# A change to a kernel

A Trainium2 kernel in raw Bass. Each change is traced through the code before it is run; then its result is given, and at the end why.

## The kernel

This version passes the check below. Parts that the changes do not touch are left out, as marked.

~~~python
from contextlib import ExitStack
import concourse.bass as bass
from concourse import mybir
F32 = mybir.dt.float32
BF16 = mybir.dt.bfloat16
I32 = mybir.dt.int32
ALU = mybir.AluOpType
ACT = mybir.ActivationFunctionType
AX = mybir.AxisListType
P = 128
B = 8
D = 128
H = 16
HG = 4
NG = H // HG
NEG = -1.0e30
EPS = 1e-5
def build_program(nc, x, itype, ilang, exp_wi, exp_wo, sh_wi, sh_wo, gate_vecs, gate_w1, gate_w2,
                  wq, wk, wv, wo, bo, ad_w1, ad_b1, ad_w2, ad_b2, ad_gamma, ad_beta,
                  ln1_w, c_attn, c_proj, ln2_w, router_w, moe_w1, moe_w2, out):
    NT, E, _ = gate_vecs.shape[0], exp_wi.shape[0], 0
    NS, FS = sh_wi.shape[0], sh_wi.shape[2]
    FC = FS // P
    A = ad_w1.shape[2]
    NE = router_w.shape[1]
    MC = moe_w1.shape[1] // NE // P
    DH1 = wq.shape[1] // H
    DH2 = D // H
    NCH = wq.shape[1] // P
    GB = 4
    GT = GB * P
    with ExitStack() as ctx:
        def sb(name, shape, dt=F32):
            return ctx.enter_context(nc.sbuf_tensor(name, shape, dt))
        def sem(name):
            return ctx.enter_context(nc.semaphore(name))
        bank = [ctx.enter_context(nc.psum_tensor(f"bank{i}", [P, 512], F32)) for i in range(8)]
# ... lines 38 to 59 left out
        cp_s = sb("cp_s", [P, D])
        rw_s = sb("rw_s", [P, NE])
# ... lines 62 to 65 left out
        ident = sb("ident", [P, P])
# ... lines 67 to 69 left out
        headmask = sb("headmask", [P, H])
# ... lines 71 to 97 left out
        negmax = [[sb(f"negmax{t}_{i}", [P, H]) for i in range(2)] for t in range(2)]
        rowsum = [[sb(f"rowsum{t}_{i}", [P, H]) for i in range(2)] for t in range(2)]
        rinv = [[sb(f"rinv{t}_{i}", [P, H]) for i in range(2)] for t in range(2)]
        probT = [[sb(f"probT{t}_{i}", [P, HG, P]) for i in range(2)] for t in range(2)]
        oT1 = sb("oT1", [P, NCH, P])
        x2T = sb("x2T", [P, P])
        x2b = sb("x2b", [P, D])
        hA = sb("hA", [A, P])
        x3, xn, xg, yn, y_s, u2, zn, z_s = (eT[:, i] for i in range(B))
        u_all, acc, zT = sT[:, 0], sT[:, 1], sT[:, 2]
        stat = sb("stat", [P, 3, 6])
        mv = sb("mv", [P, 3, 2])
        veps = sb("veps", [P, 3])
        rstd = sb("rstd", [P, 3])
        yT = sb("yT", [P, P])
        qk2 = [sb(f"qk2_{i}", [P, 2, P]) for i in range(2)]
        k2 = [ew[i][:, :].rearrange("p (h k) -> p h k", h=H) for i in range(2)]
        v2 = [sb(f"v2_{i}", [P, H * (P + DH2)]) for i in range(2)]
        oT2 = sb("oT2", [P, P])
        lg = sb("lg", [P, B, NE])
        r_a = sb("r_a", [P, B, NE])
        r_b = sb("r_b", [P, B, NE])
        r_c = sb("r_c", [P, B, NE])
        r_m = sb("r_m", [P, B])
        oh1 = sb("oh1", [P, B, NE])
        oh2 = sb("oh2", [P, B, NE])
        wtok = sb("wtok", [P, B, NE])
        hM = [xTw[:, i // 2, (i % 2) * GB:(i % 2 + 1) * GB, :].rearrange("p b t -> p (b t)") for i in range(4)]
        ld_idx, ld_bc, ld_x, ld_xb = sem("ld_idx"), sem("ld_bc"), sem("ld_x"), sem("ld_xb")
        ld_share = [sem(f"ld_share{i}") for i in range(NS)]
        ld_exp = [sem(f"ld_exp{i}") for i in range(3)]
        ld_gate, ld_qkv, ld_wo, ld_ffn, ld_moe = sem("ld_gate"), sem("ld_qkv"), sem("ld_wo"), sem("ld_ffn"), sem("ld_moe")
        ld_ad = [sem(f"ld_ad{i}") for i in range(2)]
        stored = sem("stored")
        id_done, const_done, pad_done, xbo_done = sem("id_done"), sem("const_done"), sem("pad_done"), sem("xbo_done")
        pool_chain, dve_chain = sem("pool_chain"), sem("dve_chain")
        xT_psum, xT_done, xTw_done = sem("xT_psum"), sem("xT_done"), sem("xTw_done")
        gv_done, gv_exp = sem("gv_done"), sem("gv_exp")
        up_done, relu_act, relu_dve, down_done = sem("up_done"), sem("relu_act"), sem("relu_dve"), sem("down_done")
        shared_out, expert_out = sem("shared_out"), sem("expert_out")
        gate_mm, gate_relu, gate_q, gate_shift, gate_exp = (sem("gate_mm"), sem("gate_relu"), sem("gate_q"),
                                                            sem("gate_shift"), sem("gate_exp"))
        combined = sem("combined")
        proj_done, qv_evac, k_evac = sem("proj_done"), sem("qv_evac"), sem("k_evac")
        scores, negmax_done, exp_done, rinv_done, norm_done, pT_psum, pT_done, pv_done = (
            [sem(f"{name}{t}") for t in (1, 2)]
            for name in ("scores", "negmax_done", "exp_done", "rinv_done", "norm_done", "pT_psum", "pT_done", "pv_done"))
        oT_done, wo_done, x2_done = sem("oT_done"), sem("wo_done"), sem("x2_done")
        f1_mm, x2T_done, hA_done, x2b_done = sem("f1_mm"), sem("x2T_done"), sem("hA_done"), sem("x2b_done")
        var_done, rstd_done, y_done, yT_done = sem("var_done"), sem("rstd_done"), sem("y_done"), sem("yT_done")
        u_done, qk_done, v_done, k2_done = sem("u_done"), sem("qk_done"), sem("v_done"), sem("k2_done")
        oT2_done, b_mm, u2_done, varz_done, rstdz_done = (sem("oT2_done"), sem("b_mm"), sem("u2_done"),
                                                          sem("varz_done"), sem("rstdz_done"))
        z_done, zT_done, lg_done, acc_init = sem("z_done"), sem("zT_done"), sem("lg_done"), sem("acc_init")
        r_shift, r_exp = sem("r_shift"), sem("r_exp")
        moe_up, gelu_done, moe_down, moe_acc = sem("moe_up"), sem("gelu_done"), sem("moe_down"), sem("moe_acc")
        jobs = [("shared", 0, 0), ("shared", 0, 1), ("picked", 0), ("shared", 0, 2), ("picked", 1),
                ("picked", 2), ("picked", 3), ("shared", 1, 0), ("picked", 4), ("shared", 1, 1),
                ("picked", 5), ("shared", 1, 2), ("picked", 6), ("picked", 7)]
        uses, first_use, job_of = [FC if j[0] == "shared" else 2 for j in jobs], [], []
        for k, n in enumerate(uses):
            first_use.append(len(job_of))
            job_of += [k] * n
        n_uses = len(job_of)
        group_jobs = len(jobs) // 2
        group_uses = len(job_of) // 2
        picked_job = [k for k, j in enumerate(jobs) if j[0] == "picked"]
        b_proj, b_adapt, b_score, b_probT, b_out1, b_out2 = bank[0], bank[1], bank[2:4], bank[4:6], bank[6], bank[7]
        n_steps = B + 5
        chunks_at = {(B, "d"): (0, 1, 2, 3), (B + 1, "a"): (4,), (B + 1, "b"): (5,), (B + 1, "c"): (6,), (B + 1, "d"): (7,),
# ... lines 168 to 171 left out
        def at_step(s):
            return [e if 0 <= e < B else None for e in (s + 1, s, s - 1, s - 2, s - 3, s - 4, s - 5)]
        def hidden_bank(n):
            return bank[n % 4] if n < group_uses else (b_score[1], b_probT[1])[n % 2]
        def shared_bank(si):
            return bank[4 + si % 2] if si < NS else b_out2
        def picked_bank(b):
            return bank[6] if b < GB else b_adapt
# ... lines 180 to 186 left out
        def hidden_moe(n):
            return (b_score[0], b_probT[0], b_score[1], b_probT[1])[n % (2 if n < NE * MC else 4)]
        def relu_sem(n):
            return relu_act if n % 2 == 0 else relu_dve
        block = ctx.enter_context(nc.Block())
        @block.sync
        def _(sp):
# ... lines 194 to 200 left out
            def load_experts(b):
                t = sp.value_load(idx[0:1, b:b + 1], min_val=0, max_val=E - 2)
                if b >= 3:
                    sp.wait_ge(down_done, picked_job[b - 3] + 1)
                sp.dma_start(ewi[b % 3][:, :, :], exp_wi[bass.ds(t, 2)].rearrange("e d f -> d e f")).then_inc(ld_exp[b % 3], 16)
                sp.dma_start(ewo[b % 3][:, :, :, :],
                             exp_wo[bass.ds(t, 2)].rearrange("e (c p) d -> p e c d", p=P)).then_inc(ld_exp[b % 3], 16)
            def load_adapter(b):
                n = sp.value_load(idx[0:1, B + b:B + b + 1], min_val=0, max_val=ad_w1.shape[0] - 1)
                s = b % 2
                if b >= 2:
                    sp.wait_ge(u_done, b - 1)
                row = lambda w: w[bass.ds(n, 1), :]
                sp.dma_start(aw1[s][:, :], ad_w1[bass.ds(n, 1)].rearrange("n h a -> (n h) a")).then_inc(ld_ad[s], 16)
                sp.dma_start(aw2[s][:, :], ad_w2[bass.ds(n, 1)].rearrange("n a h -> (n a) h")).then_inc(ld_ad[s], 16)
                sp.dma_start(ab1[s][:, :], row(ad_b1).rearrange("n a -> a n")).then_inc(ld_ad[s], 16)
                sp.dma_start(ab2[s][:, :], row(ad_b2).broadcast_to([P, D])).then_inc(ld_ad[s], 16)
                sp.dma_start(agam[s][:, :], row(ad_gamma).broadcast_to([P, D])).then_inc(ld_ad[s], 16)
                sp.dma_start(abet[s][:, :], row(ad_beta).broadcast_to([P, D])).then_inc(ld_ad[s], 16)
            sp.dma_start(swi[:, 1, :], sh_wi[1]).then_inc(ld_share[1], 16)
            sp.dma_start(swo[:, 1], sh_wo[1].rearrange("(c p) d -> p c d", p=P)).then_inc(ld_share[1], 16)
# ... lines 222 to 236 left out
            load_adapter(1)
            sp.dma_start(ln1_bc[:, :], ln1_w.rearrange("(o d) -> o d", o=1).broadcast_to([P, D])).then_inc(ld_ffn, 16)
            sp.dma_start(ln2_bc[:, :], ln2_w.rearrange("(o d) -> o d", o=1).broadcast_to([P, D])).then_inc(ld_ffn, 16)
            sp.dma_start(ca_s[:, :], c_attn).then_inc(ld_ffn, 16)
            sp.dma_start(cp_s[:, :], c_proj).then_inc(ld_ffn, 16)
            sp.dma_start(rw_s[:, :], router_w).then_inc(ld_ffn, 16)
            sp.wait_ge(down_done, len(jobs))
            sp.dma_start(mw1[:, :], moe_w1).then_inc(ld_moe, 16)
# ... lines 245 to 253 left out
        def _(pool):
            g = nc.gpsimd
            steps = [0]
            def link(ins):
                steps[0] += 1
                ins.then_inc(pool_chain, 1)
                pool.wait_ge(pool_chain, steps[0])
# ... lines 261 to 263 left out
            pool.wait_ge(id_done, 1)
            g.tensor_copy(ident_bf[:, :], ident[:, :]).then_inc(const_done, 1)
            g.memset(ones[:, :], 1.0).then_inc(const_done, 1)
            g.memset(minus_half[:, :], -0.5).then_inc(const_done, 1)
            link(g.memset(causal[:, :, :], 0.0))
            g.affine_select(out=causal[:, :, :], in_=causal[:, :, :], compare_op=ALU.is_ge, fill=NEG, base=0,
                            pattern=[[0, HG], [-1, P]], channel_multiplier=1).then_inc(const_done, 1)
            link(g.memset(headmask[:, :], float(DH2) ** -0.5))
            link(g.affine_select(out=headmask[:, :], in_=headmask[:, :], compare_op=ALU.is_ge, fill=0.0, base=0,
                                 pattern=[[-DH2, H]], channel_multiplier=1))
            g.affine_select(out=headmask[:, :], in_=headmask[:, :], compare_op=ALU.is_ge, fill=0.0, base=DH2 - 1,
                            pattern=[[DH2, H]], channel_multiplier=-1).then_inc(const_done, 1)
            for e in range(NE):
                g.memset(rank[:, :, e:e + 1], float(NE - e)).then_inc(const_done, 1)
            for s in range(2):
                g.memset(k1[s][:, :, :, :], 0.0).then_inc(pad_done, 1)
# ... lines 280 to 286 left out
            def normalise(t, b, gr_):
                heads = slice(gr_ * HG, (gr_ + 1) * HG)
                part = prob[t][b % 2][:, heads, :]
                pool.wait_ge(rinv_done[t], NG * b + gr_ + 1)
                g.tensor_tensor(part, part, rinv[t][b % 2][:, heads].unsqueeze(2).broadcast_to([P, HG, P]),
                                ALU.mult).then_inc(norm_done[t], 1)
            def power(k, ready, count, done):
                pool.wait_ge(ready, count)
                g.tensor_tensor(rstd[:, k:k + 1], veps[:, k:k + 1], minus_half[:, :], ALU.pow).then_inc(done, 1)
            for step in range(n_steps):
# ... lines 297 to 310 left out
                if c2 is not None:
                    power(2, varz_done, c2 + 1, rstdz_done)
                    g.tensor_tensor(acc[:, c2, :], u2[:, :], x2[:, c2, :], ALU.add).then_inc(acc_init, 1)
        @block.tensor
        def _(pe):
            mm = nc.tensor.matmul
            pe.wait_ge(id_done, 1)
            for b in range(B):
                pe.wait_ge(ld_x if b < GB else ld_xb, 16)
                nc.tensor.transpose(bank[6 + b // GB][:, (b % GB) * P:(b % GB + 1) * P], x_all[:, b, :],
                                    ident[:, :]).then_inc(xT_psum, 1)
            def up(k):
                job = jobs[k]
# ... lines 324 to 373 left out
            def gate_in(grp):
                entries = slice(grp * GB, (grp + 1) * GB)
                pe.wait_ge(ld_gate, 32)
                pe.wait_ge(shared_out, NS * (grp + 1))
                pe.wait_ge(expert_out, GB * (grp + 1))
                pe.wait_ge(xT_done, 2)
                parts = [eT[:, entries, 0]] + [sT[:, i, entries, 0] for i in range(NS)]
                for j, part in enumerate(parts):
                    last = mm(gate_bank[grp][:, 0:GB], gw1[:, j, :], part, start=(j == 0), stop=(j == NS))
                last.then_inc(gate_mm, 1)
            def gate_out(grp):
                pe.wait_ge(gate_q, grp + 1)
                pe.wait_ge(const_done, 5 + NE)
                mm(gate_bank[grp][:, GB:GB + GB * 4], ones[:, :], gq[:, :, :], start=True, stop=True).then_inc(gate_mm, 1)
            for k in range(group_jobs):
                up(k)
# ... lines 390 to 418 left out
            def free_scores(t, m):
                if m:
                    pe.wait_ge(exp_done[t], m)
            def score1(b, g):
                free_scores(0, b * NG + g)
                pe.wait_ge(qv_evac, 4 * b + 1 + g // 2)
                pe.wait_ge(k_evac, 2 * b + 1 + g // 2)
                for c in range(2):
                    ch = 2 * g + c
                    last = mm(b_score[0][:, c * 256:(c + 1) * 256], q1[b % 2][:, ch, :],
                              k1[b % 2][:, ch, :, :], start=True, stop=True)
                last.then_inc(scores[0], 1)
            def transpose_probs(t, b, g):
                m = b * NG + g
                pe.wait_ge(norm_done[t], m + 1)
                if m:
                    pe.wait_ge(pT_done[t], m)
                for h in range(HG):
                    last = nc.tensor.transpose(b_probT[t][:, h * P:(h + 1) * P],
                                               prob[t][b % 2][:, g * HG + h, :], ident[:, :])
                last.then_inc(pT_psum[t], 1)
            def values1(b, g):
                m = b * NG + g
                if g == 0 and b:
                    pe.wait_ge(x2_done, b)
                if g == 2:
                    pe.wait_ge(oT_done, 2 * b + 1)
                pe.wait_ge(qv_evac, 4 * b + 4)
                pe.wait_ge(pT_done[0], m + 1)
                for h in range(HG):
                    head = g * HG + h
                    ch, odd = divmod(head, 2)
                    last = mm(b_out1[odd * DH1:(odd + 1) * DH1, (ch % 4) * P:(ch % 4 + 1) * P],
                              v1[b % 2][:, head * DH1:(head + 1) * DH1], probT[0][m % 2][:, h, :],
                              start=True, stop=True)
                last.then_inc(pv_done[0], 1)
            def output1(b):
                pe.wait_ge(ld_wo, 32)
                pe.wait_ge(oT_done, 2 * b + 2)
                for c in range(NCH):
                    last = mm(b_out1[:, 0:D], oT1[:, c, :], wo_s[:, c, :], start=(c == 0), stop=(c == NCH - 1))
                last.then_inc(wo_done, 1)
            def adapter_transpose(a):
                pe.wait_ge(x2_done, a + 1)
                if a:
                    pe.wait_ge(v_done, a)
                nc.tensor.transpose(b_adapt[:, 0:P], x2[:, a, :], ident[:, :]).then_inc(f1_mm, 1)
            def adapter_in(a):
                pe.wait_ge(ld_ad[a % 2], 96 * (a // 2 + 1))
                pe.wait_ge(x2T_done, a + 1)
                mm(b_adapt[0:A, 128:256], aw1[a % 2][:, :], x2T[:, :], start=True, stop=True).then_inc(f1_mm, 1)
            def adapter_out(a):
                pe.wait_ge(hA_done, a + 1)
                mm(b_adapt[:, 256:384], hA[:, :], aw2[a % 2][:, :], start=True, stop=True).then_inc(f1_mm, 1)
            def y_transpose(a):
                pe.wait_ge(y_done, a + 1)
                nc.tensor.transpose(b_adapt[:, 384:512], y_s[:, :], ident[:, :]).then_inc(f1_mm, 1)
            def project2(a):
                pe.wait_ge(ld_ffn, 80)
                pe.wait_ge(yT_done, a + 1)
                mm(b_adapt[:, 0:P], ca_s[:, 0:D], yT[:, :], start=True, stop=True)
                mm(b_adapt[:, P:2 * P], ca_s[:, D:2 * D], yT[:, :], start=True, stop=True)
                mm(b_adapt[:, 2 * P:3 * P], yT[:, :], ca_s[:, 2 * D:3 * D], start=True, stop=True).then_inc(f1_mm, 1)
            def score2(b, g):
                free_scores(1, b * NG + g)
                pe.wait_ge(k2_done, b + 1)
                mm(b_score[1][:, :], ident_bf[:, :], causal[:, :, :], start=True, stop=False)
                mm(b_score[1][:, :], qk2[b % 2][:, 0, :], k2[b % 2][:, g * HG:(g + 1) * HG, :],
                   start=False, stop=True).then_inc(scores[1], 1)
            def values2(b, g):
                m = b * NG + g
                if g == 0 and b:
                    pe.wait_ge(u2_done, b)
                pe.wait_ge(v_done, b + 1)
                pe.wait_ge(pT_done[1], m + 1)
                for h in range(HG):
                    head = g * HG + h
                    last = mm(b_out2[:, 0:P], v2[b % 2][:, head * P:(head + 1) * P], probT[1][m % 2][:, h, :],
                              start=(head == 0), stop=(head == H - 1))
                last.then_inc(pv_done[1], 1)
            def output2(b):
                pe.wait_ge(oT2_done, b + 1)
                if b:
                    pe.wait_ge(lg_done, b)
                mm(b_out2[:, 128:256], oT2[:, :], cp_s[:, :], start=True, stop=True).then_inc(b_mm, 1)
            def z_transpose(b):
                pe.wait_ge(z_done, b + 1)
                if b + 1 < B:
                    pe.wait_ge(oT2_done, b + 2)
                nc.tensor.transpose(b_out2[:, 256:384], z_s[:, :], ident[:, :]).then_inc(b_mm, 1)
            def router(b):
                pe.wait_ge(zT_done, b + 1)
                mm(b_out2[:, 384:384 + NE], zT[:, b, :], rw_s[:, :], start=True, stop=True).then_inc(b_mm, 1)
            def moe_in(n):
                g, ec = divmod(n, NE * MC)
                if n == 0:
                    pe.wait_ge(ld_moe, 32)
                    pe.wait_ge(exp_done[0], B * NG)
                    pe.wait_ge(pT_done[0], B * NG)
                if n == NE * MC:
                    pe.wait_ge(exp_done[1], B * NG)
                    pe.wait_ge(pT_done[1], B * NG)
                if ec == 0:
                    pe.wait_ge(zT_done, GB * (g + 1))
                if n >= 2:
                    pe.wait_ge(gelu_done, n - (1 if n < NE * MC + 2 else 3))
                mm(hidden_moe(n)[:, :], mw1[:, ec * P:(ec + 1) * P],
                   zT[:, g * GB:(g + 1) * GB, :], start=True, stop=True).then_inc(moe_up, 1)
            def moe_out(k):
                g, e = divmod(k, NE)
# ... lines 529 to 531 left out
                if k >= 2:
                    pe.wait_ge(moe_acc, k - 1)
                for bb in range(GB):
                    for c in range(MC):
                        last = mm(b_moe[k % 2][:, bb * P:(bb + 1) * P],
                                  hM[(MC * k + c) % 4][:, bb * P:(bb + 1) * P], mw2[:, e * MC + c, :],
                                  start=(c == 0), stop=(c == MC - 1))
# ... lines 539 to 545 left out
            def moe(step, place):
                for n in chunks_at.get((step, place), ()):
                    moe_in(n)
                for k in units_at.get((step, place), ()):
                    moe_out(k)
            for step in range(n_steps):
# ... lines 552 to 554 left out
                for g in range(NG):
# ... lines 556 to 576 left out
                    if a is not None and g == 0:
                        adapter_in(a)
                    if a is not None and g == 1:
                        adapter_out(a)
                    if c2 is not None and g:
                        values2(c2, g - 1)
                    moe(step, g)
                if c1 is not None:
                    values1(c1, NG - 1)
                if c2 is not None:
                    values2(c2, NG - 1)
                if pn is not None:
                    project(pn, 4)
                if a is not None:
                    y_transpose(a)
                if c1 is not None:
                    output1(c1)
                moe(step, "a")
                if r is not None:
                    z_transpose(r)
                if pn is not None:
                    project(pn, 5)
                moe(step, "b")
                if a is not None:
                    project2(a)
                if r is not None:
                    router(r)
                moe(step, "c")
                if c2 is not None:
                    output2(c2)
                moe(step, "d")
            for k in range(NE, 2 * NE):
                for c in range(MC):
                    moe_in(MC * k + c)
                if k > NE:
                    moe_out(k - 1)
            moe_out(2 * NE - 1)
        @block.scalar
        def _(act):
            a_ = nc.scalar.activation
            act.dma_start(idx_bc[:, :], itype.rearrange("(o b) -> o b", o=1).broadcast_to([P, B])).then_inc(ld_bc, 16)
            act.dma_start(gv[:, :, :], gate_vecs.rearrange("(o t) e -> o t e", o=1).broadcast_to([P, NT, E])).then_inc(ld_bc, 16)
            act.dma_start(bo_bc[:, :], bo.rearrange("(o d) -> o d", o=1).broadcast_to([P, D])).then_inc(ld_wo, 16)
            act.wait_ge(gv_done, 1)
            a_(gv[:, :, :], gv[:, :, :], ACT.Exp, scale=10.0).then_inc(gv_exp, 1)
            def relu(n):
                act.wait_ge(up_done, n + 1)
                if n >= 8:
                    act.wait_ge(down_done, job_of[n - 8] + 1)
                a_(hid[n % 8][:, :], hidden_bank(n)[:, :], ACT.Relu).then_inc(relu_act, 1)
            def shared_evac(k):
                _, grp, i = jobs[k]
                act.wait_ge(down_done, k + 1)
                a_(sT[:, i, grp * GB:(grp + 1) * GB, :], shared_bank(grp * NS + i)[:, :],
                   ACT.Copy).then_inc(shared_out, 1)
            def gate_relu_of(grp):
                act.wait_ge(gate_mm, 2 * grp + 1)
                if grp:
                    act.wait_ge(gate_q, grp)
                a_(gr[:, :], gate_bank[grp][:, 0:GB], ACT.Relu).then_inc(gate_relu, 1)
            def gate_exp_of(grp):
                part = slice(grp * GB, (grp + 1) * GB)
                act.wait_ge(gate_shift, grp + 1)
                a_(gl[:, part, :], gl[:, part, :], ACT.Exp).then_inc(gate_exp, 1)
            def relus(k):
                for n in range(first_use[k], first_use[k] + uses[k]):
                    if n % 2 == 0:
                        relu(n)
            def job_out(k):
                if jobs[k][0] == "shared":
                    shared_evac(k)
# ... lines 648 to 657 left out
            def exponentials(t, b, g):
                m = b * NG + g
                act.wait_ge(negmax_done[t], m + 1)
                if m >= 2 * NG:
                    act.wait_ge(pT_psum[t], m - 2 * NG + 1)
                for h in range(HG):
                    head = g * HG + h
                    last = a_(prob[t][b % 2][:, head, :], b_score[t][:, h * P:(h + 1) * P], ACT.Exp,
                              bias=negmax[t][b % 2][:, head:head + 1], accum_out=rowsum[t][b % 2][:, head:head + 1])
                last.then_inc(exp_done[t], 1)
            def evac_probs(t, b, g):
                m = b * NG + g
                act.wait_ge(pT_psum[t], m + 1)
                if m >= 2:
                    act.wait_ge(pv_done[t], m - 1)
                a_(probT[t][m % 2][:, :, :], b_probT[t][:, :], ACT.Copy).then_inc(pT_done[t], 1)
            def evac_q(b, half):
                act.wait_ge(proj_done, 6 * b + 1 + half)
                if b >= 2:
                    act.wait_ge(scores[0], NG * (b - 1))
                a_(q1[b % 2][:, 4 * half:4 * half + 4, :], b_proj[:, :], ACT.Copy,
                   scale=float(DH1) ** -0.5).then_inc(qv_evac, 1)
            def evac_v(b, half):
                act.wait_ge(proj_done, 6 * b + 5 + half)
                if b >= 2:
                    act.wait_ge(pv_done[0], NG * (b - 1))
                a_(v1[b % 2][:, half * 512:(half + 1) * 512], b_proj[:, :], ACT.Copy).then_inc(qv_evac, 1)
            def gelu(n):
                act.wait_ge(moe_up, n + 1)
                if n >= 4:
                    act.wait_ge(moe_down, (n - 4) // MC + 1)
                a_(hM[n % 4][:, :], hidden_moe(n)[:, :], ACT.Gelu).then_inc(gelu_done, 1)
            def router_exp(grp):
                part = slice(grp * GB, (grp + 1) * GB)
                act.wait_ge(r_shift, grp + 1)
                a_(r_c[:, part, :], r_a[:, part, :], ACT.Exp).then_inc(r_exp, 1)
            for j in range(6):
                if j < 2:
# ... lines 696 to 702 left out
            for step in range(n_steps):
# ... lines 704 to 706 left out
                for g in range(NG):
                    slot = NG * step + g
                    if c1 is not None:
                        evac_probs(0, c1, g)
                    if pn is not None and g < 2:
                        evac_q(pn, g)
                    if n1 is not None:
                        exponentials(0, n1, g)
                    if c2 is not None:
                        evac_probs(1, c2, g)
                    if slot in up_in_slot:
                        relus(up_in_slot[slot])
                    if slot in down_in_slot:
                        job_out(down_in_slot[slot])
                    if step == 2 and g == 0:
                        gate_exp_of(1)
                    if n2 is not None:
                        exponentials(1, n2, g)
                    if a is not None and g == 0:
                        act.wait_ge(f1_mm, 5 * a + 2)
                        a_(hA[:, :], b_adapt[0:A, 128:256], ACT.Relu, bias=ab1[a % 2][:, :]).then_inc(hA_done, 1)
                    if step == B + 1 and g == 0:
                        router_exp(0)
                    for n in chunks_at.get((step, g), ()):
                        gelu(n)
                if pn is not None:
                    evac_v(pn, 0)
                    evac_v(pn, 1)
                if a is not None:
                    act.wait_ge(f1_mm, 5 * a + 5)
                    if a >= 2:
                        act.wait_ge(scores[1], NG * (a - 1))
                    a_(qk2[a % 2][:, :, :], b_adapt[:, 0:2 * P], ACT.Copy).then_inc(qk_done, 1)
                for place in "abcd":
                    for n in chunks_at.get((step, place), ()):
                        gelu(n)
            router_exp(1)
            for n in range(NE * MC, 2 * NE * MC):
                gelu(n)
        @block.vector
        def _(dve):
            v = nc.vector
            steps = [0]
            def link(ins):
                steps[0] += 1
                ins.then_inc(dve_chain, 1)
                dve.wait_ge(dve_chain, steps[0])
            def bc(ap, n):
                return ap.unsqueeze(len(ap.shape)).broadcast_to(list(ap.shape) + [n])
            dve.wait_ge(ld_bc, 32)
            v.tensor_copy(idx_f[:, :], idx_bc[:, :])
            link(v.tensor_reduce(gvm[:, :], gv[:, :, :], AX.X, ALU.max))
            v.tensor_tensor(gv[:, :, :], gv[:, :, :], bc(gvm[:, :], E), ALU.subtract).then_inc(gv_done, 1)
            for half in range(2):
                dve.wait_ge(xT_psum, GB * (half + 1))
# ... lines 762 to 775 left out
            for j in range(2):
                v.tensor_tensor(xTw[:, j, :, :], xT[:, :, :], bc(wab[:, j, :], P), ALU.mult).then_inc(xTw_done, 1)
            def relu(n):
                dve.wait_ge(up_done, n + 1)
                if n >= 8:
                    dve.wait_ge(down_done, job_of[n - 8] + 1)
                v.tensor_scalar(hid[n % 8][:, :], hidden_bank(n)[:, :], 0.0, None, ALU.max).then_inc(relu_dve, 1)
            def gate_products(grp):
                dve.wait_ge(gate_relu, grp + 1)
                if grp:
                    dve.wait_ge(gate_mm, 2 * grp)
                v.tensor_tensor(gq[:, :, :], bc(gr[:, :], 4), gw2[:, :].unsqueeze(1).broadcast_to([P, GB, 4]),
                                ALU.mult).then_inc(gate_q, 1)
            def gate_max(grp):
                part = slice(grp * GB, (grp + 1) * GB)
                dve.wait_ge(gate_mm, 2 * grp + 2)
                logits = gate_bank[grp][:, GB:GB + GB * 4].rearrange("p (b j) -> p b j", j=4)
                link(v.tensor_reduce(gm[:, part], logits, AX.X, ALU.max))
                v.tensor_tensor(gl[:, part, :], logits, bc(gm[:, part], 4), ALU.subtract).then_inc(gate_shift, 1)
            def gate_norm(grp):
                part = slice(grp * GB, (grp + 1) * GB)
                dve.wait_ge(gate_exp, grp + 1)
                link(v.tensor_reduce(gm[:, part], gl[:, part, :], AX.X, ALU.add))
                link(v.reciprocal(gm[:, part], gm[:, part]))
                link(v.tensor_tensor(gl[:, part, :], gl[:, part, :], bc(gm[:, part], 4), ALU.mult))
            def combine(b):
                grp = b // GB
                dve.wait_ge(expert_out, GB * (grp + 1))
                dve.wait_ge(shared_out, NS * (grp + 1))
                link(v.tensor_scalar(cT[:, b, :], eT[:, b, :], gl[:, b, 0:1], None, ALU.mult))
                for i in range(NS):
                    ins = v.scalar_tensor_tensor(cT[:, b, :], sT[:, i, b, :], gl[:, b, i + 1:i + 2], cT[:, b, :],
                                                 op0=ALU.mult, op1=ALU.add)
                    if i < NS - 1:
                        link(ins)
                ins.then_inc(combined, 1)
            def relus(k):
                for n in range(first_use[k], first_use[k] + uses[k]):
                    if n % 2:
                        relu(n)
            def job_out(k):
                if jobs[k][0] == "picked":
                    b = jobs[k][1]
                    dve.wait_ge(down_done, k + 1)
                    v.tensor_copy(eT[:, b, :], picked_bank(b)[:, 0:P]).then_inc(expert_out, 1)
# ... lines 821 to 833 left out
            def rowmax(t, b, g):
                dve.wait_ge(scores[t], NG * b + g + 1)
                v.tensor_reduce(negmax[t][b % 2][:, g * HG:(g + 1) * HG],
                                b_score[t][:, :].rearrange("p (h k) -> p h k", h=HG), AX.X, ALU.max,
                                negate=True).then_inc(negmax_done[t], 1)
            def inverse(t, b, g):
                dve.wait_ge(exp_done[t], NG * b + g + 1)
                v.reciprocal(rinv[t][b % 2][:, g * HG:(g + 1) * HG],
                             rowsum[t][b % 2][:, g * HG:(g + 1) * HG]).then_inc(rinv_done[t], 1)
            def evac_k(b, half):
                dve.wait_ge(pad_done, 4)
                dve.wait_ge(proj_done, 6 * b + 3 + half)
                if b >= 2:
                    dve.wait_ge(scores[0], NG * (b - 1))
                for odd in range(2):
                    rows = slice(odd * DH1, (odd + 1) * DH1)
                    last = v.tensor_copy(k1[b % 2][rows, 4 * half:4 * half + 4, odd, :],
                                         b_proj[rows, :].rearrange("p (c k) -> p c k", c=4))
                last.then_inc(k_evac, 1)
            def evac_o(b, half):
                dve.wait_ge(pv_done[0], NG * b + 2 * half + 2)
                if b:
                    dve.wait_ge(wo_done, b)
                v.tensor_copy(oT1[:, 4 * half:4 * half + 4, :], b_out1[:, :]).then_inc(oT_done, 1)
            def variance(k, src, done):
                link(v.bn_stats(stat[:, k, :], src))
                link(v.bn_aggr(mv[:, k, :], stat[:, k, :]))
                v.tensor_scalar(veps[:, k:k + 1], mv[:, k, 1:2], EPS, None, ALU.add).then_inc(done, 1)
            def standardise(k, dst, src):
                link(v.tensor_scalar(dst, src, mv[:, k, 0:1], rstd[:, k:k + 1], ALU.subtract, ALU.mult))
            def router_weights(grp):
                part = slice(grp * GB, (grp + 1) * GB)
                lg_, a_, b_, rk = lg[:, part, :], r_a[:, part, :], r_b[:, part, :], rank[:, part, :]
                o1, o2, w_, m_ = oh1[:, part, :], oh2[:, part, :], wtok[:, part, :], r_m[:, part]
                def pick(dst):
                    link(v.tensor_tensor(b_, lg_, bc(m_, NE), ALU.is_equal))
                    link(v.tensor_tensor(b_, b_, rk, ALU.mult))
                    link(v.tensor_reduce(m_, b_, AX.X, ALU.max))
                    link(v.tensor_tensor(dst, rk, bc(m_, NE), ALU.is_equal))
                dve.wait_ge(lg_done, GB * (grp + 1))
                link(v.tensor_reduce(m_, lg_, AX.X, ALU.max))
                v.tensor_tensor(a_, lg_, bc(m_, NE), ALU.subtract).then_inc(r_shift, 1)
                pick(o1)
                link(v.scalar_tensor_tensor(lg_, o1, NEG, lg_, op0=ALU.mult, op1=ALU.add))
                link(v.tensor_reduce(m_, lg_, AX.X, ALU.max))
                pick(o2)
                link(v.tensor_tensor(o1, o1, o2, ALU.add))
                dve.wait_ge(r_exp, grp + 1)
                link(v.tensor_tensor(w_, r_c[:, part, :], o1, ALU.mult))
                link(v.tensor_reduce(m_, w_, AX.X, ALU.add))
                link(v.reciprocal(m_, m_))
                link(v.tensor_tensor(w_, w_, bc(m_, NE), ALU.mult))
            def moe_add(k):
                g, e = divmod(k, NE)
                if e == 0:
                    dve.wait_ge(acc_init, GB * (g + 1))
                dve.wait_ge(moe_down, k + 1)
                if e:
                    dve.wait_ge(moe_acc, k)
                for bb in range(GB):
                    b = g * GB + bb
                    last = v.scalar_tensor_tensor(acc[:, b, :], (b_proj, b_out1)[k % 2][:, bb * P:(bb + 1) * P],
                                                  wtok[:, b, e:e + 1], acc[:, b, :], op0=ALU.mult, op1=ALU.add)
                last.then_inc(moe_acc, 1)
            for j in range(6):
# ... lines 899 to 906 left out
            for step in range(n_steps):
# ... lines 908 to 910 left out
                for g in range(NG):
# ... lines 912 to 916 left out
                    if a is not None and g == 0:
                        dve.wait_ge(f1_mm, 5 * a + 1)
                        v.tensor_copy(x2T[:, :], b_adapt[:, 0:P]).then_inc(x2T_done, 1)
                    if pn is not None and g >= 2:
                        evac_k(pn, g - 2)
                    if a is not None and g == 2:
                        dve.wait_ge(rstd_done, 2 * a + 1)
                        standardise(0, xn[:, :], x3[:, :])
                        link(v.tensor_tensor(xg[:, :], xn[:, :], agam[a % 2][:, :], ALU.mult))
                        v.tensor_tensor(u_all[:, a, :], xg[:, :], abet[a % 2][:, :], ALU.add).then_inc(u_done, 1)
                        dve.wait_ge(u_done, a + 1)
                        variance(1, u_all[:, a, :], var_done)
                    if slot in up_in_slot:
# ... lines 930 to 943 left out
                    if a is not None and g == 1:
                        dve.wait_ge(f1_mm, 5 * a + 3)
                        dve.wait_ge(x2b_done, a + 1)
                        link(v.tensor_tensor(x3[:, :], b_adapt[:, 256:384], x2b[:, :], ALU.add))
                        variance(0, x3[:, :], var_done)
                    if a is not None and g == 3:
                        dve.wait_ge(rstd_done, 2 * a + 2)
                        standardise(1, yn[:, :], u_all[:, a, :])
                        dve.wait_ge(ld_ffn, 80)
                        v.tensor_tensor(y_s[:, :], yn[:, :], ln1_bc[:, :], ALU.mult).then_inc(y_done, 1)
                    if step == B + 1 and g == 0:
                        router_weights(0)
                    for k in units_at.get((step, g), ()):
# ... lines 957 to 959 left out
                if c1 is not None:
                    evac_o(c1, 1)
                if n2 is not None:
                    inverse(1, n2, NG - 1)
                if c2 is not None:
                    dve.wait_ge(pv_done[1], NG * (c2 + 1))
                    v.tensor_copy(oT2[:, :], b_out2[:, 0:P]).then_inc(oT2_done, 1)
                if a is not None:
                    dve.wait_ge(f1_mm, 5 * a + 4)
                    v.tensor_copy(yT[:, :], b_adapt[:, 384:512]).then_inc(yT_done, 1)
                if c1 is not None:
                    dve.wait_ge(wo_done, c1 + 1)
                    dve.wait_ge(xbo_done, 1)
                    v.tensor_tensor(x2[:, c1, :], b_out1[:, 0:D], xbo[:, c1, :], ALU.add).then_inc(x2_done, 1)
                if r is not None:
                    dve.wait_ge(b_mm, 3 * r + 2)
                    v.tensor_copy(zT[:, r, :], b_out2[:, 256:384]).then_inc(zT_done, 1)
                if a is not None:
                    dve.wait_ge(qk_done, a + 1)
                    if a >= 2:
                        dve.wait_ge(pv_done[1], NG * (a - 1))
                    v.tensor_copy(v2[a % 2][:, :].rearrange("p (h w) -> p h w", h=H)[:, :, 0:DH2],
                                  b_adapt[:, 2 * P:3 * P].rearrange("p (h d) -> p h d", h=H)).then_inc(v_done, 1)
                if r is not None:
                    dve.wait_ge(b_mm, 3 * r + 3)
                    v.tensor_copy(lg[:, r, :], b_out2[:, 384:384 + NE]).then_inc(lg_done, 1)
                if c2 is not None:
                    dve.wait_ge(b_mm, 3 * c2 + 1)
                    if c2:
                        dve.wait_ge(acc_init, c2)
                    v.tensor_tensor(u2[:, :], b_out2[:, 128:256], u_all[:, c2, :], ALU.add).then_inc(u2_done, 1)
                    dve.wait_ge(u2_done, c2 + 1)
                    variance(2, u2[:, :], varz_done)
                if a is not None:
                    dve.wait_ge(const_done, 5 + NE)
                    if a >= 2:
                        dve.wait_ge(scores[1], NG * (a - 1))
                    v.tensor_tensor(k2[a % 2][:, :, :], qk2[a % 2][:, 1:2, :].broadcast_to([P, H, P]),
                                    bc(headmask[:, :], P), ALU.mult).then_inc(k2_done, 1)
                if c2 is not None:
                    dve.wait_ge(rstdz_done, c2 + 1)
                    standardise(2, zn[:, :], u2[:, :])
                    v.tensor_tensor(z_s[:, :], zn[:, :], ln2_bc[:, :], ALU.mult).then_inc(z_done, 1)
                for place in "abcd":
                    for k in units_at.get((step, place), ()):
                        moe_add(k)
            router_weights(1)
            for k in range(NE, 2 * NE):
                moe_add(k)
_INS = ["x", "itok_B_0_2", "itok_B_0_8", "L0_cond_expert_wi", "L0_cond_expert_wo", "L0_cond_share_wi",
        "L0_cond_share_wo", "L0_cond_gate_vecs", "L0_cond_gate_w1", "L0_cond_gate_w2", "L0_attn_Wq", "L0_attn_Wk",
        "L0_attn_Wv", "L0_attn_Wo", "L0_attn_bo", "L0_cond2_W1", "L0_cond2_b1", "L0_cond2_W2", "L0_cond2_b2",
        "L0_cond2_gamma", "L0_cond2_beta", "L0_ffn_ln1_w", "L0_ffn_c_attn_w", "L0_ffn_c_proj_w", "L0_ffn_ln2_w",
        "L0_ffn_router_w", "L0_ffn_w1", "L0_ffn_w2"]
_OUT_SHAPE = (8, 128, 128)
def kernel(**inputs):
# ... lines 1016 to 1020 left out
    for name in _INS:
        a = np.ascontiguousarray(inputs[name])
        arrays[f"in_{name}"] = a
        args.append(nc.dram_tensor(f"in_{name}", a.shape, mybir.dt.from_np(a.dtype), kind="ExternalInput").ap())
    args.append(nc.dram_tensor("out_0", _OUT_SHAPE, F32, kind="ExternalOutput").ap())
# ... lines 1026 to 1029 left out
~~~

## The check

Each version is built for the chip and then run in the instruction-level simulator with its race detector on. The run must end, and the outputs must be finite and agree with the reference within bounds. A version can fail by a data race, a semaphore race, a deadlock, NaN or inf, wrong values, a read of memory that it has not written, or a refusal by the build. The simulator fills memory that was never written with NaN and refuses most reads of bytes that still belong to an earlier tile.

## Change 1, to the kernel above

~~~diff
--- before.py
+++ after.py
@@ -110,7 +110,7 @@
         veps = sb("veps", [P, 3])
         rstd = sb("rstd", [P, 3])
         yT = sb("yT", [P, P])
-        qk2 = [sb(f"qk2_{i}", [P, 2, P]) for i in range(2)]
+        q2 = [sb(f"q2_{i}", [P, P]) for i in range(2)]
         k2 = [ew[i][:, :].rearrange("p (h k) -> p h k", h=H) for i in range(2)]
         v2 = [sb(f"v2_{i}", [P, H * (P + DH2)]) for i in range(2)]
         oT2 = sb("oT2", [P, P])
@@ -145,9 +145,10 @@
         oT_done, wo_done, x2_done = sem("oT_done"), sem("wo_done"), sem("x2_done")
         f1_mm, x2T_done, hA_done, x2b_done = sem("f1_mm"), sem("x2T_done"), sem("hA_done"), sem("x2b_done")
         var_done, rstd_done, y_done, yT_done = sem("var_done"), sem("rstd_done"), sem("y_done"), sem("yT_done")
-        u_done, qk_done, v_done, k2_done = sem("u_done"), sem("qk_done"), sem("v_done"), sem("k2_done")
-        oT2_done, b_mm, u2_done, varz_done, rstdz_done = (sem("oT2_done"), sem("b_mm"), sem("u2_done"),
-                                                          sem("varz_done"), sem("rstdz_done"))
+        u_done, q_done, v_done, k2_done = sem("u_done"), sem("q_done"), sem("v_done"), sem("k2_done")
+        oT2_done, out2_psum, u2_done, varz_done, rstdz_done = (sem("oT2_done"), sem("out2_psum"), sem("u2_done"),
+                                                               sem("varz_done"), sem("rstdz_done"))
+        zT_psum, lg_psum = sem("zT_psum"), sem("lg_psum")
         z_done, zT_done, lg_done, acc_init = sem("z_done"), sem("zT_done"), sem("lg_done"), sem("acc_init")
         r_shift, r_exp = sem("r_shift"), sem("r_exp")
         moe_up, gelu_done, moe_down, moe_acc = sem("moe_up"), sem("gelu_done"), sem("moe_down"), sem("moe_acc")
@@ -461,6 +462,8 @@
             def adapter_transpose(a):
                 pe.wait_ge(x2_done, a + 1)
                 if a:
+                    pe.wait_ge(q_done, a)
+                    pe.wait_ge(k2_done, a)
                     pe.wait_ge(v_done, a)
                 nc.tensor.transpose(b_adapt[:, 0:P], x2[:, a, :], ident[:, :]).then_inc(f1_mm, 1)
             def adapter_in(a):
@@ -481,9 +484,10 @@
                 mm(b_adapt[:, 2 * P:3 * P], yT[:, :], ca_s[:, 2 * D:3 * D], start=True, stop=True).then_inc(f1_mm, 1)
             def score2(b, g):
                 free_scores(1, b * NG + g)
+                pe.wait_ge(q_done, b + 1)
                 pe.wait_ge(k2_done, b + 1)
                 mm(b_score[1][:, :], ident_bf[:, :], causal[:, :, :], start=True, stop=False)
-                mm(b_score[1][:, :], qk2[b % 2][:, 0, :], k2[b % 2][:, g * HG:(g + 1) * HG, :],
+                mm(b_score[1][:, :], q2[b % 2][:, :], k2[b % 2][:, g * HG:(g + 1) * HG, :],
                    start=False, stop=True).then_inc(scores[1], 1)
             def values2(b, g):
                 m = b * NG + g
@@ -499,16 +503,21 @@
             def output2(b):
                 pe.wait_ge(oT2_done, b + 1)
                 if b:
-                    pe.wait_ge(lg_done, b)
-                mm(b_out2[:, 128:256], oT2[:, :], cp_s[:, :], start=True, stop=True).then_inc(b_mm, 1)
+                    pe.wait_ge(zT_done, b)
+                if b and b % GB == 0:
+                    pe.wait_ge(lg_done, b // GB)
+                mm(b_out2[:, 128:256], oT2[:, :], cp_s[:, :], start=True, stop=True).then_inc(out2_psum, 1)
             def z_transpose(b):
                 pe.wait_ge(z_done, b + 1)
                 if b + 1 < B:
                     pe.wait_ge(oT2_done, b + 2)
-                nc.tensor.transpose(b_out2[:, 256:384], z_s[:, :], ident[:, :]).then_inc(b_mm, 1)
-            def router(b):
-                pe.wait_ge(zT_done, b + 1)
-                mm(b_out2[:, 384:384 + NE], zT[:, b, :], rw_s[:, :], start=True, stop=True).then_inc(b_mm, 1)
+                nc.tensor.transpose(b_out2[:, 256:384], z_s[:, :], ident[:, :]).then_inc(zT_psum, 1)
+            def router(grp):
+                pe.wait_ge(zT_done, GB * (grp + 1))
+                for bb in range(GB):
+                    last = mm(b_out2[:, 384 + bb * NE:384 + (bb + 1) * NE], zT[:, grp * GB + bb, :], rw_s[:, :],
+                              start=True, stop=True)
+                last.then_inc(lg_psum, 1)
             def moe_in(n):
                 g, ec = divmod(n, NE * MC)
                 if n == 0:
@@ -599,8 +608,8 @@
                 moe(step, "b")
                 if a is not None:
                     project2(a)
-                if r is not None:
-                    router(r)
+                if r is not None and r % GB == GB - 1:
+                    router(r // GB)
                 moe(step, "c")
                 if c2 is not None:
                     output2(c2)
@@ -732,11 +741,6 @@
                 if pn is not None:
                     evac_v(pn, 0)
                     evac_v(pn, 1)
-                if a is not None:
-                    act.wait_ge(f1_mm, 5 * a + 5)
-                    if a >= 2:
-                        act.wait_ge(scores[1], NG * (a - 1))
-                    a_(qk2[a % 2][:, :, :], b_adapt[:, 0:2 * P], ACT.Copy).then_inc(qk_done, 1)
                 for place in "abcd":
                     for n in chunks_at.get((step, place), ()):
                         gelu(n)
@@ -870,7 +874,7 @@
                     link(v.tensor_tensor(b_, b_, rk, ALU.mult))
                     link(v.tensor_reduce(m_, b_, AX.X, ALU.max))
                     link(v.tensor_tensor(dst, rk, bc(m_, NE), ALU.is_equal))
-                dve.wait_ge(lg_done, GB * (grp + 1))
+                dve.wait_ge(lg_done, grp + 1)
                 link(v.tensor_reduce(m_, lg_, AX.X, ALU.max))
                 v.tensor_tensor(a_, lg_, bc(m_, NE), ALU.subtract).then_inc(r_shift, 1)
                 pick(o1)
@@ -972,30 +976,30 @@
                     dve.wait_ge(xbo_done, 1)
                     v.tensor_tensor(x2[:, c1, :], b_out1[:, 0:D], xbo[:, c1, :], ALU.add).then_inc(x2_done, 1)
                 if r is not None:
-                    dve.wait_ge(b_mm, 3 * r + 2)
+                    dve.wait_ge(zT_psum, r + 1)
                     v.tensor_copy(zT[:, r, :], b_out2[:, 256:384]).then_inc(zT_done, 1)
                 if a is not None:
-                    dve.wait_ge(qk_done, a + 1)
+                    dve.wait_ge(const_done, 5 + NE)
+                    dve.wait_ge(f1_mm, 5 * a + 5)
+                    if a >= 2:
+                        dve.wait_ge(scores[1], NG * (a - 1))
+                    v.tensor_copy(q2[a % 2][:, :], b_adapt[:, 0:P]).then_inc(q_done, 1)
+                    v.tensor_tensor(k2[a % 2][:, :, :], b_adapt[:, P:2 * P].unsqueeze(1).broadcast_to([P, H, P]),
+                                    bc(headmask[:, :], P), ALU.mult).then_inc(k2_done, 1)
                     if a >= 2:
                         dve.wait_ge(pv_done[1], NG * (a - 1))
                     v.tensor_copy(v2[a % 2][:, :].rearrange("p (h w) -> p h w", h=H)[:, :, 0:DH2],
                                   b_adapt[:, 2 * P:3 * P].rearrange("p (h d) -> p h d", h=H)).then_inc(v_done, 1)
-                if r is not None:
-                    dve.wait_ge(b_mm, 3 * r + 3)
-                    v.tensor_copy(lg[:, r, :], b_out2[:, 384:384 + NE]).then_inc(lg_done, 1)
+                if r is not None and r % GB == GB - 1:
+                    dve.wait_ge(lg_psum, r // GB + 1)
+                    v.tensor_copy(lg[:, r + 1 - GB:r + 1, :], b_out2[:, 384:384 + GB * NE]).then_inc(lg_done, 1)
                 if c2 is not None:
-                    dve.wait_ge(b_mm, 3 * c2 + 1)
+                    dve.wait_ge(out2_psum, c2 + 1)
                     if c2:
                         dve.wait_ge(acc_init, c2)
                     v.tensor_tensor(u2[:, :], b_out2[:, 128:256], u_all[:, c2, :], ALU.add).then_inc(u2_done, 1)
                     dve.wait_ge(u2_done, c2 + 1)
                     variance(2, u2[:, :], varz_done)
-                if a is not None:
-                    dve.wait_ge(const_done, 5 + NE)
-                    if a >= 2:
-                        dve.wait_ge(scores[1], NG * (a - 1))
-                    v.tensor_tensor(k2[a % 2][:, :, :], qk2[a % 2][:, 1:2, :].broadcast_to([P, H, P]),
-                                    bc(headmask[:, :], P), ALU.mult).then_inc(k2_done, 1)
                 if c2 is not None:
                     dve.wait_ge(rstdz_done, c2 + 1)
                     standardise(2, zn[:, :], u2[:, :])
~~~

### Trace

1. The diff in order.
- `qk2` (two [P,2,P]) becomes `q2` (two [P,P]).
- `qk_done` becomes `q_done`. `b_mm` splits into `out2_psum`, `zT_psum`, `lg_psum`.
- `adapter_transpose` gains waits on `q_done` and `k2_done`.
- `score2` gains a `q_done` wait and reads `q2`.
- `output2` waits `zT_done` and, every GB entries, `lg_done`.
- `z_transpose` increments `zT_psum`. `router(grp)` does four matmuls into b_out2 columns 384 up.
- The PE call of `router` runs only when `r % GB == GB - 1`.
- The ScalarE copy of qk2 is removed.
- `router_weights` waits `lg_done >= grp + 1`.
- DVE: zT waits `zT_psum`; q2 and k2 come straight from b_adapt; lg is copied per group; u2 waits `out2_psum`; the late k2 block is removed.

2. Step numbering. `at_step` yields (s+1, s, s-1, s-2, s-3, s-4, s-5), matching pn, n1, c1, a, n2, c2, r by their printed use (the unpacking is left out). So in one step r = c2 - 1, and score2 of an entry runs one step after its project2. `n_steps` is 13, so r reaches 7 at step 12, where c2 is None.

3. Names, space, semaphores. q2 is F32, as qk2 was; 1024 bytes per partition are freed. There are two more semaphores on a printed total near 90, against the 256 on the core, of which some are reserved. Every printed `qk2`, `qk_done` and `b_mm` use is replaced. PE left-out lines (down, project, moe_out) cannot be searched for the old names.

4. Is q2/k2 on DVE legal and ordered after project2? `dve.wait_ge(f1_mm, 5 * a + 5)`: per entry f1_mm rises for transpose, in, out, y and project2, five. a=0 gives 5, a=3 gives 20, a=7 gives 40. Only the third project2 matmul increments, but matmuls complete in program order per the Trainium skill's TensorE page, so all three outputs are in. The k2 multiply has one PSUM tensor (b_adapt, broadcast [P,H,P]) and one SBUF tensor (`bc(headmask)`), within the one-PSUM-input limit. `unsqueeze(1).broadcast_to` has the same form as the gw2 operand. headmask is covered by `const_done >= 5 + NE`: bf16 identity, ones, minus_half, causal, headmask are five, then NE ranks.

5. Overwrite of q2/k2. For a=2 (step 4), `scores[1] >= 4`: score2 of entry 0, the last reader of slot 0, ran four groups at step 3. For a=7 the wait is 24, entries 0 to 5. The wait precedes both writes. The k2 buffers alias `ew`; its declaration is left out. The first k2 write, at step 2, follows f1_mm 5, and project2(0) sits behind the PE's expert matmuls: `gate_exp_of(1)` at step 2, g 0 already needs those outputs. The dropped ScalarE handoff carried a read of b_adapt, not an `ew` access.

6. Does score2 see complete q and k? It waits `q_done >= b+1` and `k2_done >= b+1`, each incremented once per entry by DVE on the producing op. Operands are [P,P] and [P,4,P], output 512 columns, as before. The causal matmul that opens the group is unchanged.

7. b_adapt collisions. Formerly ScalarE read the bank and DVE waited `qk_done` to read v. Now the q, k and v reads all lie on DVE. The next PE write there is `adapter_transpose(a+1)`, which waits q_done, k2_done and v_done at a+1. ScalarE's read into hA waits 5a+2, and `adapter_out` waits hA_done, so that read ends before project2. No two engines meet on this bank.

8. Router inputs and outputs. At step 8 r=3: `router(0)` waits `zT_done >= 4`, met by the DVE zT copy of r=3 in that step. At step 12 `router(1)` waits 8. rw_s is covered by project2's `ld_ffn` 80 earlier on PE. Each matmul writes NE columns; do four fit? 384 + 4*NE stays within 512 for NE up to 32; NE comes from the input and is not printed. Every matmul has start=True: it clears bits over the bank but keeps data, so neighbouring logits survive. values2's open group in columns 0:128 is closed before, since `values2(c2, NG - 1)` precedes z_transpose and router.

9. b_out2 readers against PE writes. DVE order is oT2, zT, (q, k, v), lg, u2.
- z_transpose(3) waits `oT2_done >= 5`, so the oT2 read of c2=4 is finished. The u2 read of entry 3 precedes z_done 4.
- router(0) follows zT_done 4; DVE then touches b_out2 only after lg_psum 1.
- output2(4): `zT_done >= 4` and `lg_done >= 1`, so the lg read is done. output2(5), with no router that step, waits `zT_done >= 5`, the only outstanding read. output2(0) has no earlier r. output2(7), at step 11, waits 7 with r=6.
- values2(b,0) waits `u2_done >= b`; the earlier reads of that step were already gated by output2.
- At step 12, z_transpose(7) waits z_done 8, after the last u2 read. The new guard drops a lg wait only where no lg read exists.

10. Logit consumers. `lg[:, r+1-GB:r+1, :]` is 0:4 at r=3 and 4:8 at r=7. The 3-D destination and flat source hold equal counts, the shape pairing of the oT1 copy. `router_weights(0)` at step 9 waits 1, set at step 8; `router_weights(1)`, after the loop, waits 2, set at step 12. The wait supplies completion for the same-engine read.

11. Can the new order hang? Step 8: DVE waits f1_mm 35 (a=6) after its zT copy. PE reaches project2(6) through z_transpose (z_done from step 7), project and moe "b"; project2 itself waits yT_done, issued before zT on DVE. Then router needs zT_done, already past; DVE does q, k, v and lg; output2 needs lg_done; DVE u2 needs output2. The chain only runs forward. The old v copy, through qk_done, needed the same f1_mm 5a+5 at this place, so project and moe "b" gain no new DVE dependency. `scores[1]` and `pv_done[1]` counts belong to earlier steps.

12. Waits removed with ScalarE's block: f1_mm 5a+5 and scores[1]. Its next b_adapt access waits 5(a+1)+2, and exponentials wait negmax, so neither was needed elsewhere in the printed code.

13. z_s and u2. DVE overwrites z_s after `zT_psum >= r+1` with r=c2-1, so z_transpose has finished reading it. u2 still waits `acc_init >= c2`, Pool's read. With k2 gone between variance(2) and standardise(2), `rstdz_done` still orders rstd; Pool needs only varz_done for it. `zT_psum`, `lg_psum` and `out2_psum` each have only PE as producer.

14. Weighing: no fault is met. The riskiest new access is output2's write into b_out2 beside DVE's zT and lg reads; `pe.wait_ge(zT_done, b)` and the conditional `lg_done` wait close it. What remains is an old name or count in left-out lines. Forecast: the version should pass.

Verdict before the run: it passes the check (chance of passing: 91 in 100).

### Result

The version passed the check.

## Why change 1 passed

A near version failed with a data race:

~~~text
PsumBankConflict: PSUM bank conflict (core 0): Activation READ(bank1) and the earlier DVE READ(bank1) both use PSUM bank 1, partitions 0-31, and nothing orders them: the earlier instruction is DVE instruction #146 and engine Activation is only synchronized with DVE instructions through #143.
Prior Instruction I-4088 : DVE TensorCopy out=[dt.float32@v2_0_set:[[2176, 128], [136, 16], [1, 8]]] in=[dt.float32@bank1_set+256:[[512, 128], [1, 128]]]  update:S[v_done]++1
Current Instruction I-3119 : ACT Activation wait:S[f1_mm]>=5 out=[dt.float32@q2_0_set:[[128, 128], [1, 128]]] in=[dt.float32@bank1_set:[[512, 128], [1, 128]], 0, 1, 0] func=ActivationFunctionType.Copy  update:S[q_done]++1
~~~

From that version to this one:

~~~diff
--- before.py
+++ after.py
@@ -742,9 +742,4 @@
                     evac_v(pn, 0)
                     evac_v(pn, 1)
-                if a is not None:
-                    act.wait_ge(f1_mm, 5 * a + 5)
-                    if a >= 2:
-                        act.wait_ge(scores[1], NG * (a - 1))
-                    a_(q2[a % 2][:, :], b_adapt[:, 0:P], ACT.Copy).then_inc(q_done, 1)
                 for place in "abcd":
                     for n in chunks_at.get((step, place), ()):
@@ -989,4 +984,5 @@
                     if a >= 2:
                         dve.wait_ge(scores[1], NG * (a - 1))
+                    v.tensor_copy(q2[a % 2][:, :], b_adapt[:, 0:P]).then_inc(q_done, 1)
                     v.tensor_tensor(k2[a % 2][:, :, :], b_adapt[:, P:2 * P].unsqueeze(1).broadcast_to([P, H, P]),
                                     bc(headmask[:, :], P), ALU.mult).then_inc(k2_done, 1)
~~~

The place most likely to break was bank 1, `b_adapt`, after `project2`: three results in one bank, to be read as q, k and v. The PSUM skill page gives the rule: two different engines on one bank and 32-partition quadrant collide, reads against reads included, whatever the columns.

In the near version ScalarE copied q with `a_(q2[a % 2][:, :], b_adapt[:, 0:P], ACT.Copy)`, gated only by `f1_mm` and `scores[1]`. DVE read k and v from the same bank after the same `f1_mm` count. The message names the pair: DVE's v copy, `update:S[v_done]++1`, and the Activation read waiting `S[f1_mm]>=5`, "nothing orders them".

This version drops the ScalarE copy and issues `v.tensor_copy(q2[a % 2][:, :], b_adapt[:, 0:P]).then_inc(q_done, 1)` on DVE, so all three readers share one engine. PE returns to the bank in `adapter_transpose` only after `q_done`, `k2_done` and `v_done` reach `a`. ScalarE's remaining read, into `hA`, is ordered before `adapter_out` by `hA_done`.

In the kernel before the change ScalarE did read this bank, but DVE's v copy waited `dve.wait_ge(qk_done, a + 1)`, and k came from `qk2` in SBUF.

On a chip. No chip run of this version is shown, and a pass in the simulator leaves that open.

The trace in hindsight. Step 7 decided it: the q, k and v reads "all lie on DVE", and step 4 counts `f1_mm` correctly (5, 20, 40).

Step 5's argument about the `ew` alias rested on left-out lines, the `ew` declaration among them. Step 8's fit of four logit blocks rested on the unprinted NE; the pass settles both for the simulator, as it does the old names possibly left in unprinted PE lines. Step 2's mapping to names was inferred.

Step 9 holds in "the only outstanding read": by `output2(5)` the u2 read of entry 4 is already ordered, by `u2_done` 5 in `values2(5, 0)` and `z_done` 5 in `z_transpose(4)`.

Step 11 has two slips that leave its conclusion standing. At step 8 `at_step` gives `pn` as None, so no `project` call lies on the path. The `pv_done[1]` count does not belong to earlier steps: `NG * (a - 1)` is 20 at a=6 and includes entry 4, which is c2 of the same step. DVE's oT2 copy, earlier in that step, has already waited for the same 20.

To carry over. When PSUM evacuations of one bank are moved between engines or a handoff semaphore is removed, list every engine that reads the bank and check that something orders each pair, reads against reads included.
